# A change to a kernel

A Trainium2 kernel in raw Bass. Each change is traced through the code before it is run; then its result is given, and at the end why.

## The inputs

The reference program's inputs, by name, type and shape:

~~~text
x: float32 [3125, 128]
src: int32 [103125]
dst: int32 [103125]
edge_attr_4: float32 [103125, 4]
edge_attr_8: float32 [103125, 8]
edge_type_32: int32 [103125]
edge_weight1: float32 [103125, 1]
node_vec1: float32 [3125, 1]
L0_gnn_w_lin1_s: float32 [32, 32]
L0_gnn_w_lin1_v: float32 [32, 32]
L0_gnn_fc_w1: float32 [8, 64]
L0_gnn_fc_w2: float32 [64, 128]
L0_gnn_w_lin2_s: float32 [64, 32]
L0_gnn_w_lin2_v: float32 [64, 32]
L1_gnn_weight: float32 [8, 128, 128]
L1_gnn_w_comp: float32 [32, 8]
L1_gnn_bias_param: float32 [128]
~~~

## The kernel

This version passes the check below. Parts that the changes do not touch are left out, as marked.

~~~python
import concourse.bass as bass
from concourse import mybir
from contextlib import ExitStack
FP32 = mybir.dt.float32
BF16 = mybir.dt.bfloat16
I32 = mybir.dt.int32
ALU = mybir.AluOpType
ACT = mybir.ActivationFunctionType
AX = mybir.AxisListType
NODES = 3125
FEAT = 128
EDGES = 103125
MUL = 32
HID = 64
BASES = 8
RELS = 32
NB = 125
BLOCKS = NODES // NB
GB = 5
GROUPS = BLOCKS // GB
WIN = 24
HALF = 512
K = HALF // 128
H = 2
TILES = H * K
CHUNK = H * HALF
CHUNKS = -(-EDGES // CHUNK)
TAIL = EDGES - (CHUNKS - 1) * CHUNK
TAIL1 = TAIL - HALF
LAST = CHUNKS - 1
PAIRS = CHUNKS // 2
assert HALF < TAIL < CHUNK and CHUNKS % 2 == 1 and CHUNKS <= 128
WINDOWS = -(-NODES // WIN)
ACC_N = NODES + WIN - 1
COEF = 4
QA = 4
QB = 3
Q = QA + QB
EPS = 1e-5
SILU_NORM = 1.6791767923989418
NUM_NEIGHBORS = 16.0
FC1_SCALE = 8 ** -0.5
LIN2_SCALE = MUL ** -0.5 * SILU_NORM * HID ** -0.5 * NUM_NEIGHBORS ** -0.5 * (2 * MUL) ** -0.5
INV_SQRT3 = 3.0 ** -0.5
PAD_LOW = -1.0
PAD_HIGH = 8192.0
def gnn_two_layers(nc, x, src, dst, ea4, ea8, etype, eweight, lin1_s, lin1_v, fc1, fc2, lin2_s, lin2_v,
                   weight, w_comp, bias, table0, table1, out):
    ctx = ExitStack()
    with ctx:
        def sb(name, shape, dt):
            return ctx.enter_context(nc.sbuf_tensor(name, shape, dt))
        def sem(name):
            return ctx.enter_context(nc.semaphore(name))
        ident = sb("ident", [128, 128], FP32)
# ... lines 56 to 77 left out
        hn = sb("hn", [NB, 2, GB, FEAT], FP32)
        hT = sb("hT", [FEAT, 2, GB, NB], FP32)
        rows_out = sb("rows_out", [NB, 2, GB, FEAT], FP32)
        acc = [sb(f"acc{n}", [FEAT, ACC_N], FP32) for n in range(2)]
        acc_y = sb("acc_y", [FEAT, NODES], FP32)
        src_t = sb("src_t", [128, CHUNKS, TILES], I32)
        rel_t = sb("rel_t", [128, CHUNKS, TILES], FP32)
        ew_t = sb("ew_t", [128, CHUNKS, TILES], FP32)
        et_rows = sb("et_rows", [CHUNKS, CHUNK], BF16)
# ... lines 87 to 95 left out
        general = sb("general", [1, 1], I32)
        ea8_c = sb("ea8_c", [128, 2, H, K * 8], FP32)
        ea4_c = sb("ea4_c", [128, 2, H, K * COEF], FP32)
        idx_c = sb("idx_c", [128, 2, TILES], I32)
        got = sb("got", [128, 2, TILES, FEAT], FP32)
        xT = sb("xT", [TILES * 8, 2, 128], FP32)
        hid = sb("hid", [128, 2, TILES // 2, 128], FP32)
        onehot = sb("onehot", [128, 2, TILES, WIN], FP32)
# ... lines 104 to 110 left out
        src_f = rows[:, 0:1024]
# ... lines 112 to 118 left out
        psum = ctx.enter_context(nc.psum_tensor("psum", [128, 8, 512], FP32))
# ... lines 120 to 130 left out
        cast = sem("cast")
        consts_f = sem("consts_f")
# ... lines 133 to 149 left out
            def __init__(self, n):
                self.stat = sem(f"stat{n}")
                self.aggr = sem(f"aggr{n}")
                self.var = sem(f"var{n}")
                self.root = sem(f"root{n}")
                self.inv = sem(f"inv{n}")
                self.nmr = sem(f"nmr{n}")
                self.normed = sem(f"normed{n}")
                self.stored = [sem(f"stored{n}_0"), sem(f"stored{n}_1")]
        n0, n1 = Norm(0), Norm(1)
        class Pass:
            def __init__(self, n):
                self.idx_ready = sem(f"idx_ready{n}")
                self.gathered = [sem(f"gathered{n}_0"), sem(f"gathered{n}_1")]
                self.onehot = sem(f"onehot{n}")
                self.oc_done = sem(f"oc_done{n}")
                self.agg_done = sem(f"agg_done{n}")
                self.sums_copied = sem(f"sums_copied{n}")
                self.out_done = sem(f"out_done{n}")
                self.acc_done = sem(f"acc_done{n}")
        p0, p1 = Pass(0), Pass(1)
        gather_turn = sem("gather_turn")
# ... lines 172 to 175 left out
        silu_done = sem("silu_done")
        w_done = sem("w_done")
        prod_done = sem("prod_done")
        sel_ready = sem("sel_ready")
        typ_done = sem("typ_done")
        typ1_done = sem("typ1_done")
        cf_done = sem("cf_done")
# ... lines 183 to 190 left out
        N_WEIGHTS = TILES + 2 + 8 + K + 2 + 1
        EARLY_POOL = 5
        AGG0 = 6
        OUT_BANK = 7
        IN_BANKS = ((0, 3), (3, 2))
        def in_bank(bank, n):
            return psum[:, bank, 0:n * 128].rearrange("p (b f) -> p b f", b=n)
        def blocks_of(t, g, n=GB):
            return t.rearrange("(b p) f -> p b f", p=NB)[:, bass.ds(g * GB, n), :]
        def chunks_done(i, r):
            return r * CHUNKS + i + 1
        def slot_uses(slot, m, r):
            return r * (PAIRS + 1 - slot) + m + 1
        def ea_loads(slot, m, r, loads):
            return 16 * (r * (PAIRS + 3 if slot == 0 else PAIRS) + m + loads)
        def pairs_done(m, r):
            return r * (PAIRS + 1) + m + 1
        def pairs(eng, first, body, last):
            first(0, 0, 0)
            first(1, 1, 0)
            with eng.Fori(1, PAIRS) as m:
                for s in range(2):
                    body(m * 2 + s, s, m)
            last(LAST, 0, PAIRS)
        block = ctx.enter_context(nc.Block())
        @block.sync
        def _(sp):
            def load_x(g):
                sp.dma_start(xs[:, g * GB:(g + 1) * GB, :], blocks_of(x, g)).then_inc(x_in[g], 16)
            def load_rows(row, t, arrived):
                full = LAST * CHUNK
                sp.dma_start(row[0:LAST, :], t[0:full].rearrange("(c e) -> c e", e=CHUNK)).then_inc(arrived, 16)
                sp.dma_start(row[LAST:CHUNKS, 0:TAIL], t[full:EDGES].rearrange("(c e) -> c e", c=1)).then_inc(arrived, 16)
# ... lines 224 to 248 left out
            for g in range(K):
                sp.dma_start(wc_bd[RELS * g:RELS * (g + 1), BASES * g:BASES * (g + 1)], w_comp).then_inc(w_in, 16)
            sp.dma_start(w_base[:, 0:4, :], weight[0:4].rearrange("b i o -> i b o")).then_inc(w_in, 16)
            sp.dma_start(w_base[:, 4:8, :], weight[4:8].rearrange("b i o -> i b o")).then_inc(w_in, 16)
            sp.dma_start(bias_c[:, :], bias.rearrange("(f a) -> f a", a=1)).then_inc(w_in, 16)
            for g in range(GROUPS):
                sp.wait_ge(t0_rows, 2 * (g + 1))
                sp.dma_start(blocks_of(table0, g), rows_out[:, g % 2, :, :]).then_inc(n0.stored[g % 2], 16)
            def load(i, s, m, r):
                a8 = ea8[bass.ds(i * CHUNK, CHUNK), :].rearrange("(h p k) c -> p h (k c)", h=H, k=K)
                a4 = ea4[bass.ds(i * CHUNK, CHUNK), :].rearrange("(h p k) c -> p h (k c)", h=H, k=K)
                sp.dma_start(ea8_c[:, s, :, :], a8).then_inc(ea8_in[s], 16)
                sp.dma_start(ea4_c[:, s, :, :], a4).then_inc(ea4_in[s], 16)
            def load_after(i, s, m, r):
                sp.wait_ge(xT_done, chunks_done(i - 2, r))
                sp.wait_ge(p0.oc_done, chunks_done(i - 2, r))
                load(i, s, m, r)
            def load_last(r):
                sp.wait_ge(xT_done, chunks_done(LAST - 2, r))
                sp.wait_ge(p0.oc_done, chunks_done(LAST - 2, r))
                a, b, e = LAST * CHUNK, LAST * CHUNK + HALF, EDGES - EDGES % K
                for t, c, buf, s_in in ((ea8, 8, ea8_c, ea8_in[0]), (ea4, COEF, ea4_c, ea4_in[0])):
                    sp.dma_start(buf[:, 0, 0, :], t[a:b, :].rearrange("(p k) c -> p (k c)", k=K)).then_inc(s_in, 16)
                    sp.dma_start(buf[0:TAIL1 // K, 0, 1, :], t[b:e, :].rearrange("(p k) c -> p (k c)", k=K)).then_inc(s_in, 16)
                    sp.dma_start(buf[TAIL1 // K:TAIL1 // K + 1, 0, 1, 0:(TAIL1 % K) * c],
                                 t[e:EDGES, :].rearrange("(p k) c -> p (k c)", p=1)).then_inc(s_in, 16)
            def load_pass(r):
                load(0, 0, 0, r)
                load(1, 1, 0, r)
                with sp.Fori(1, PAIRS) as m:
                    for s in range(2):
                        load_after(m * 2 + s, s, m, r)
                load_last(r)
            load_pass(0)
            sp.wait_ge(tables, 1)
            many = sp.value_load(general[0:1, 0:1], min_val=0, max_val=1)
            with sp.If(many > 0):
# ... lines 286 to 288 left out
            for g in range(GROUPS):
                sp.wait_ge(n1.normed, (g + 1) * GB)
                sp.dma_start(blocks_of(table1, g), hn[:, g % 2, :, :]).then_inc(n1.stored[g % 2], 16)
            for g in range(GROUPS):
                sp.wait_ge(y_add, 2 * (g + 1))
# ... lines 294 to 297 left out
        def _(pool):
            for n, (row, pad) in enumerate(((src_i, 0), (dst_i, int(PAD_LOW)), (ew_f, 0.0), (et_i, 0))):
                if n:
                    pool.wait_ge(id0, n)
                nc.gpsimd.memset(row[96:CHUNKS, :], pad).then_inc(id0, 1)
            pool.wait_ge(id0, 4)
            nc.gpsimd.memset(lin1[:, :], 0.0).then_inc(zeroed, 1)
            nc.gpsimd.memset(ident[:, :], 0.0).then_inc(zeroed, 1)
            pool.wait_ge(zeroed, 2)
            nc.gpsimd.affine_select(out=ident[:, :], in_=ident[:, :], compare_op=ALU.not_equal, fill=1.0,
                                    base=0, pattern=[[-1, 128]], channel_multiplier=1).then_inc(const, 1)
            pool.wait_ge(src_in, 32)
            nc.gpsimd.tensor_copy(src_f, src_i).then_inc(cast, 1)
            nc.gpsimd.memset(fc1_bd[:, :, :], 0.0).then_inc(zeroed, 1)
            nc.gpsimd.memset(fc2_bd[:, :], 0.0).then_inc(zeroed, 1)
            nc.gpsimd.memset(wc_bd[:, :], 0.0).then_inc(zeroed, 1)
            nc.gpsimd.iota(iota_i[:, :], pattern=[[1, WIN]], base=0, channel_multiplier=0).then_inc(const, 1)
            for g in range(4):
                pool.wait_ge(const, 2 + g)
                nc.gpsimd.iota(rel_i[32 * g:32 * g + 32, :], pattern=[[1, 1]], base=0,
                               channel_multiplier=1).then_inc(const, 1)
            pool.wait_ge(const, 6)
            nc.gpsimd.memset(ones[:, :], 1.0).then_inc(const, 1)
            nc.gpsimd.memset(lin2[:, :, :], 0.0).then_inc(const, 1)
            pool.wait_ge(et_in, 32)
            nc.gpsimd.tensor_copy(et_rows[:, :], et_i).then_inc(cast, 1)
            for a in acc:
                nc.gpsimd.memset(a[:, :], 0.0).then_inc(acc_zero, 1)
            def gather_pass(p, table, r):
                def gather(i, s, m):
                    pool.wait_ge(p.idx_ready, chunks_done(i, r))
                    pool.sem_inc(gather_turn, 1)
                    for t in range(TILES):
                        pool.indirect_dma_start(
                            out=got[:, s, t, :], out_offset=None, in_=table,
                            in_offset=bass.IndirectOffsetOnAxis(ap=idx_c[:, s, t:t + 1], axis=0),
                        ).then_inc(p.gathered[s], 16)
                pairs(pool, gather, gather, gather)
            def both_paths(p, table):
                gather_pass(p, table, 0)
                many = pool.value_load(general[0:1, 0:1], min_val=0, max_val=1)
                with pool.If(many > 0):
                    with pool.Fori(1, WINDOWS) as r:
                        gather_pass(p, table, r)
            pool.wait_ge(n0.stored[0], 16 * 3)
            pool.wait_ge(n0.stored[1], 16 * 2)
            both_paths(p0, table0)
            pool.wait_ge(n1.stored[0], 16 * 3)
            pool.wait_ge(n1.stored[1], 16 * 2)
            both_paths(p1, table1)
        @block.scalar
        def _(act):
            def root(n, g):
                bl = slice(g * GB, (g + 1) * GB)
                act.wait_ge(n.var, g + 1)
                nc.scalar.activation(std[:, bl], var_eps[:, bl], ACT.Sqrt).then_inc(n.root, 1)
            def normalize(n, g):
                act.wait_ge(n.nmr, g + 1)
                for j in range(GB):
                    b = g * GB + j
                    nc.scalar.activation(hn[:, g % 2, j, :], xs[:, b, :], ACT.Relu, bias=nmr[:, b:b + 1],
                                         scale=rstd[:, b:b + 1]).then_inc(n.normed, 1)
            def copy_t0(g):
                act.wait_ge(t0_mm, (g + 1) * GB)
                if g >= 2:
                    act.wait_ge(n0.stored[g % 2], 16 * (g // 2))
                for a, n in IN_BANKS:
                    nc.scalar.activation(rows_out[:, g % 2, a:a + n, :], in_bank(2 + a // 3, n)[0:NB, :, :],
                                         ACT.Copy).then_inc(t0_rows, 1)
            def copy_table(tab, n):
                for h in range(H):
                    act.wait_ge(tr_done, K * (H * n + h + 1))
                    nc.scalar.activation(
                        tab[:, :, K * h:K * (h + 1)].rearrange("p c k -> p k c"),
                        psum[:, 5 + h, 0:K * CHUNKS].rearrange("p (k c) -> p k c", k=K),
                        ACT.Copy).then_inc(tr_copied, 1)
            def take_list(p, i, s):
                nc.scalar.activation(idx_c[:, s, :], src_t[:, bass.ds(i, 1), :].rearrange("p a t -> p (a t)"),
                                     ACT.Copy).then_inc(p.idx_ready, 1)
            def copy_sums(p, n, bank, i, s, r):
                act.wait_ge(p.agg_done, chunks_done(i, r))
                nc.scalar.activation(sums[:, 0:n, s, :, :].rearrange("p n h w -> p h n w"),
                                     psum[:, bank, 0:H * n * WIN].rearrange("p (h n w) -> p h n w", h=H, n=n),
                                     ACT.Copy).then_inc(p.sums_copied, 1)
# ... lines 382 to 400 left out
            def place(q, part, comp, stage, scale):
                rows_ = slice(MUL * part, MUL * (part + 1))
                dst_ = lin2[rows_, q, 0:MUL] if comp is None else lin2[rows_, q, MUL + comp:FEAT:3]
                nc.scalar.activation(dst_, stage[rows_, :], ACT.Copy, scale=scale).then_inc(lin2_ready, 1)
# ... lines 405 to 413 left out
            def hidden(i, s, r):
                act.wait_ge(xT_done, chunks_done(i, r))
                nc.scalar.activation(xT[:, s, :], psum[0:TILES * 8, 0, s * 128:(s + 1) * 128],
                                     ACT.Copy).then_inc(xT_copied, 1)
                act.wait_ge(hid_done, chunks_done(i, r))
                nc.scalar.activation(hid[:, s, :, :], psum[:, 1, :].rearrange("p (v e) -> p v e", e=128),
                                     ACT.Silu, scale=FC1_SCALE).then_inc(silu_done, 1)
# ... lines 421 to 425 left out
                def step(i, s, m, first=False):
                    hidden(i + 1, 1 - s, r)
                    if not first:
                        copy_sums(p0, Q, AGG0, i - 1, 1 - s, r)
                    act.wait_ge(p0.gathered[s], 16 * TILES * slot_uses(s, m, r))
                    act.wait_ge(prod_done, chunks_done(i, r))
                    take_list(p0, i + 2, s)
                def tail():
                    hidden(LAST, 0, r)
                    copy_sums(p0, Q, AGG0, LAST - 2, 0, r)
                    copy_sums(p0, Q, AGG0, LAST - 1, 1, r)
                    copy_sums(p0, Q, AGG0, LAST, 0, r)
# ... lines 438 to 451 left out
            for g in range(GROUPS):
                root(n1, g)
                if g >= 2:
                    act.wait_ge(n1.stored[g % 2], 16 * (g // 2))
                normalize(n1, g)
            def select(i, s):
                nc.scalar.activation(sel_c[:, s, :], ident_bf[0:CHUNKS, bass.ds(i, 1)].to_broadcast([CHUNKS, 32]),
                                     ACT.Copy).then_inc(sel_ready, 1)
            def edge_pass1(r):
                for s in range(2):
                    take_list(p1, s, s)
                    select(s, s)
                def step(i, s, m, first=False):
                    act.wait_ge(typ_done, chunks_done(i, r))
                    select(i + 2, s)
                    act.wait_ge(p1.gathered[s], 16 * TILES * slot_uses(s, m, r))
                    act.wait_ge(p1.agg_done, chunks_done(i, r))
                    take_list(p1, i + 2, s)
                    copy_sums(p1, BASES, 4 + s, i, s, r)
                step(0, 0, 0)
                step(1, 1, 0)
                with act.Fori(1, PAIRS - 1) as m:
                    for s in range(2):
                        step(m * 2 + s, s, m)
                step(LAST - 2, 0, PAIRS - 1)
                copy_sums(p1, BASES, 5, LAST - 1, 1, r)
                copy_sums(p1, BASES, 4, LAST, 0, r)
            edge_pass1(0)
            many = act.value_load(general[0:1, 0:1], min_val=0, max_val=1)
# ... lines 481 to 485 left out
            for g in range(GROUPS):
                cols = slice(g * GB * NB, (g + 1) * GB * NB)
                nc.scalar.activation(acc_y[:, cols], acc[1][:, cols], ACT.Relu, bias=bias_c[:, :]).then_inc(y_relu, 1)
        @block.vector
        def _(dve):
            def statistics(n, g):
                if g:
                    dve.wait_ge(n.aggr, g * GB)
                for j in range(GB):
                    nc.vector.bn_stats(stats[:, j, :], xs[:, g * GB + j, :]).then_inc(n.stat, 1)
                for j in range(GB):
                    dve.wait_ge(n.stat, g * GB + j + 1)
                    nc.vector.bn_aggr(mv[:, g * GB + j, :], stats[:, j, :]).then_inc(n.aggr, 1)
                bl = slice(g * GB, (g + 1) * GB)
                dve.wait_ge(n.aggr, (g + 1) * GB)
                nc.vector.tensor_scalar_add(var_eps[:, bl], mv[:, bl, 1], EPS).then_inc(n.var, 1)
            def factors(n, g):
                bl = slice(g * GB, (g + 1) * GB)
                dve.wait_ge(n.root, g + 1)
                nc.vector.reciprocal(rstd[:, bl], std[:, bl]).then_inc(n.inv, 1)
                dve.wait_ge(n.inv, g + 1)
                nc.vector.scalar_tensor_tensor(out=nmr[:, bl], in0=mv[:, bl, 0], scalar=-1.0, in1=rstd[:, bl],
                                               op0=ALU.mult, op1=ALU.mult).then_inc(n.nmr, 1)
            def copy_hT(g):
                dve.wait_ge(tp_done, (g + 1) * GB)
                if g >= 2:
                    dve.wait_ge(t0_mm, (g - 1) * GB)
                for a, n in IN_BANKS:
                    nc.vector.tensor_copy(hT[:, g % 2, a:a + n, :],
                                          in_bank(a // 3, n)[:, :, 0:NB]).then_inc(hT_copied, 1)
            for g in range(GROUPS):
                dve.wait_ge(x_in[g], 16)
# ... lines 518 to 521 left out
                    copy_hT(g - 2)
            factors(n0, GROUPS - 1)
            copy_hT(GROUPS - 2)
            dve.wait_ge(const, 8)
            nc.vector.tensor_copy(iota_w[:, :], iota_i[:, :]).then_inc(consts_f, 1)
            nc.vector.tensor_copy(rel_id[:, :], rel_i[:, :]).then_inc(consts_f, 1)
            nc.vector.tensor_copy(ident_bf[:, :], ident[:, :]).then_inc(consts_f, 1)
            dve.wait_ge(dst_in, 32)
            nc.vector.tensor_copy(dst_f, dst_i).then_inc(d_step, 1)
# ... lines 531 to 533 left out
            nc.vector.tensor_reduce(dmax[:, :], halves, AX.X, ALU.max).then_inc(d_step, 1)
            nc.vector.tensor_scalar(dst_hi, dst_f, 0.0, PAD_HIGH, ALU.is_lt, ALU.mult).then_inc(d_step, 1)
            dve.wait_ge(d_step, 3)
            nc.vector.tensor_tensor(dst_hi, dst_hi, dst_f, ALU.add).then_inc(d_step, 1)
# ... lines 538 to 565 left out
            def one_hot(p, i, s, r, free):
                if free:
                    dve.wait_ge(p.agg_done, chunks_done(i - 2, r))
                rel = rel_t[:, bass.ds(i, 1), :].rearrange("p a t -> p (a t)").unsqueeze(2)
                nc.vector.tensor_tensor(onehot[:, s, :, :], rel.broadcast_to([128, TILES, WIN]),
                                        iota_w[:, :].unsqueeze(1).broadcast_to([128, TILES, WIN]),
                                        ALU.is_equal).then_inc(p.onehot, 1)
            def spread(p, coefs, n, s, i, r):
                dve.wait_ge(p.onehot, chunks_done(i, r))
                o = oc[:, s, 0:TILES * n * WIN].rearrange("p (t n w) -> p t n w", t=TILES, n=n)
                nc.vector.tensor_tensor(o, coefs.unsqueeze(3).broadcast_to([128, TILES, n, WIN]),
                                        onehot[:, s, :, :].unsqueeze(2).broadcast_to([128, TILES, n, WIN]),
                                        ALU.mult).then_inc(p.oc_done, 1)
            def accumulate(p, a, m, r, slots=2):
                firsts = [dve.value_load(wmin[0:1, bass.ds(m * 2 + s, 1), h:h + 1].rearrange("p a b -> p (a b)"),
                                         min_val=0, max_val=NODES - 1) for s in range(slots) for h in range(H)]
                dve.wait_ge(p.out_done, pairs_done(m, r))
                for n, first in enumerate(firsts):
                    if not (isinstance(m, int) and m == 0 and n == 0 and isinstance(r, int) and r == 0):
                        dve.wait_ge(p.acc_done, (r * CHUNKS + m * 2) * H + n)
                    window = a[:, bass.ds(first, WIN)]
                    nc.vector.tensor_tensor(window, window, psum[:, OUT_BANK, n * WIN:(n + 1) * WIN],
                                            ALU.add).then_inc(p.acc_done, 1)
# ... lines 589 to 615 left out
            def shift_windows(by, done):
                nc.vector.tensor_scalar_add(rel_t[:, :, :], rel_t[:, :, :], float(-by)).then_inc(shifted, 1)
                nc.vector.tensor_scalar_add(wmin_f[:, :, :], wmin_f[:, :, :], float(by)).then_inc(shifted, 1)
# ... lines 619 to 629 left out
            def add_transposed(g, transposed, to, other, added):
                dve.wait_ge(transposed, (g + 1) * GB)
                for a, n in IN_BANKS:
                    bl = slice(g * GB + a, g * GB + a + n)
                    nc.vector.tensor_tensor(to(g, a, n), in_bank(2 * (g % 2) + a // 3, n)[0:NB, :, :], other[:, bl, :],
                                            ALU.add).then_inc(added, 1)
            for g in range(GROUPS):
                add_transposed(g, l0_tp, lambda g, a, n: xs[:, g * GB + a:g * GB + a + n, :], xs, l0_add)
                dve.wait_ge(l0_add, 2 * (g + 1))
                statistics(n1, g)
                if g:
                    factors(n1, g - 1)
            factors(n1, GROUPS - 1)
            def type_rows(i, s, r):
                dve.wait_ge(typ_done, chunks_done(i, r))
                nc.vector.tensor_scalar(typ1[:, s, :], psum[:, 2 * s, 0:H * 128], rel_id[:, :], None,
                                        ALU.is_equal).then_inc(typ1_done, 1)
            def edges1(i, s, m, r, free=True):
                one_hot(p1, i, s, r, free)
                dve.wait_ge(cf_done, chunks_done(i, r))
                cf = psum[:, 1 + 2 * s, 0:TILES * BASES].rearrange("p (t b) -> p t b", b=BASES)
                ew = ew_t[:, bass.ds(i, 1), :].rearrange("p a t -> p (a t)").unsqueeze(2)
                nc.vector.tensor_tensor(coef[:, s, :, :], cf, ew.broadcast_to([128, TILES, BASES]),
                                        ALU.mult).then_inc(coef_done, 1)
                dve.wait_ge(coef_done, chunks_done(i, r))
                spread(p1, coef[:, s, :, :], BASES, s, i, r)
            def edge_pass1(r):
                type_rows(0, 0, r)
                edges1(0, 0, 0, r, False)
                type_rows(1, 1, r)
                edges1(1, 1, 0, r, False)
                type_rows(2, 0, r)
                edges1(2, 0, 1, r)
                type_rows(3, 1, r)
                edges1(3, 1, 1, r)
                type_rows(4, 0, r)
                accumulate(p1, acc[1], 0, r)
                with dve.Fori(2, PAIRS) as m:
                    edges1(m * 2, 0, m, r)
                    type_rows(m * 2 + 1, 1, r)
                    edges1(m * 2 + 1, 1, m, r)
                    type_rows(m * 2 + 2, 0, r)
                    accumulate(p1, acc[1], m - 1, r)
                edges1(LAST, 0, PAIRS, r)
                accumulate(p1, acc[1], PAIRS - 1, r)
                accumulate(p1, acc[1], PAIRS, r, 1)
                dve.wait_ge(p1.acc_done, H * chunks_done(LAST, r))
            edge_pass1(0)
            many = dve.value_load(general[0:1, 0:1], min_val=0, max_val=1)
            with dve.If(many > 0):
                with dve.Fori(1, WINDOWS) as r:
                    shift_windows(-WIN, None)
                    dve.wait_ge(shifted, 3 * (WINDOWS - 1) + r * 3 - 1)
                    nc.vector.tensor_copy(wmin[:, :, :], wmin_f[:, :, :]).then_inc(shifted, 1)
                    dve.wait_ge(shifted, 3 * (WINDOWS - 1) + r * 3)
                    nc.vector.tensor_scalar_add(narrow[0:1, :], narrow[0:1, :], 0.0).then_inc(tables1, 1)
                    edge_pass1(r)
# ... lines 687 to 692 left out
        def _(pe):
# ... lines 694 to 708 left out
            def count_wide():
                pe.wait_ge(d_step, 8)
                nc.tensor.matmul(psum[:, 7, 0:1], ones[0:CHUNKS, :], nwide[:, :], start=True, stop=True)\
                    .then_inc(cnt_done, 1)
# ... lines 713 to 736 left out
            def turn_attributes(i, s, m, r, loads=1):
                pe.wait_ge(ea8_in[s], ea_loads(s, m, r, loads))
                pe.sem_inc(turn_turn, 1)
                nc.tensor.transpose(psum[0:TILES * 8, 0, s * 128:(s + 1) * 128],
                                    ea8_c[:, s, :, :].rearrange("p h c -> p (h c)"), ident[:, :]).then_inc(xT_done, 1)
            def hidden(i, s, r):
                pe.wait_ge(xT_copied, chunks_done(i, r))
                for v in range(TILES // 2):
                    last = nc.tensor.matmul(psum[:, 1, v * 128:(v + 1) * 128], fc1_bd[:, v, :], xT[:, s, :],
                                            start=True, stop=True)
                last.then_inc(hid_done, 1)
# ... lines 748 to 769 left out
            def outputs(p, n, w, m, r, slots=2):
                pe.wait_ge(p.sums_copied, r * CHUNKS + m * 2 + slots)
                if not (isinstance(m, int) and m == 0):
                    pe.wait_ge(p.acc_done, (r * CHUNKS + m * 2) * H)
                for q in range(n):
                    last = nc.tensor.matmul(psum[:, OUT_BANK, 0:slots * H * WIN], w[:, q, :],
                                            sums[:, q, 0:slots, :, :].rearrange("p s h w -> p (s h w)"),
                                            start=(q == 0), stop=(q == n - 1))
                last.then_inc(p.out_done, 1)
# ... lines 779 to 788 left out
                def even(m):
                    turn_attributes(m * 2 + 1, 1, m, r)
                    edge_weights(m * 2, 0, r, True)
                    hidden(m * 2 + 1, 1, r)
                    sums0(m * 2 - 1, 1, r, True)
                def odd(m, loads=1):
                    turn_attributes(m * 2 + 2, 0, m + 1, r, loads)
                    edge_weights(m * 2 + 1, 1, r, True)
                    outputs(p0, Q, lin2, m - 1, r)
                    hidden(m * 2 + 2, 0, r)
                    sums0(m * 2, 0, r, True)
# ... lines 800 to 830 left out
            def spread_types(i, s, r):
                pe.wait_ge(sel_ready, chunks_done(i, r))
                for k in range(K):
                    last = nc.tensor.matmul(psum[32 * k:32 * k + 32, 2 * s, 0:H * 128], sel_c[:, s, :],
                                            et_rows[:, k:CHUNK:K], start=True, stop=True)
                last.then_inc(typ_done, 1)
            def coefficients(i, s, r):
                pe.wait_ge(typ1_done, chunks_done(i, r))
                for h in range(H):
                    last = nc.tensor.matmul(psum[:, 1 + 2 * s, 32 * h:32 * (h + 1)],
                                            typ1[:, s, 128 * h:128 * (h + 1)], wc_bd[:, :], start=True, stop=True)
                last.then_inc(cf_done, 1)
            def sums1(i, s, m, r, free):
                pe.wait_ge(p1.gathered[s], 16 * TILES * slot_uses(s, m, r))
                pe.wait_ge(p1.oc_done, chunks_done(i, r))
                if free:
                    pe.wait_ge(p1.sums_copied, chunks_done(i - 2, r))
                n = BASES * WIN
                for h in range(H):
                    for k in range(K):
                        t = h * K + k
                        last = nc.tensor.matmul(psum[:, 4 + s, h * n:(h + 1) * n], got[:, s, t, :],
                                                oc[:, s, t * n:(t + 1) * n], start=(k == 0), stop=(k == K - 1))
                last.then_inc(p1.agg_done, 1)
            def edge_pass1(r):
                spread_types(0, 0, r)
                spread_types(1, 1, r)
                coefficients(0, 0, r)
                spread_types(2, 0, r)
                coefficients(1, 1, r)
                sums1(0, 0, 0, r, False)
                def even(m, free=True):
                    spread_types(m * 2 + 1, 1, r)
                    coefficients(m * 2, 0, r)
                    sums1(m * 2 - 1, 1, m - 1, r, free)
                def odd(m):
                    spread_types(m * 2 + 2, 0, r)
                    coefficients(m * 2 + 1, 1, r)
                    outputs(p1, BASES, w_base, m - 1, r)
                    sums1(m * 2, 0, m, r, True)
                even(1, False)
                odd(1)
                with pe.Fori(2, PAIRS) as m:
                    even(m)
                    odd(m)
                coefficients(LAST, 0, r)
                sums1(LAST - 1, 1, PAIRS - 1, r, True)
                outputs(p1, BASES, w_base, PAIRS - 1, r)
                sums1(LAST, 0, PAIRS, r, True)
                outputs(p1, BASES, w_base, PAIRS, r, 1)
            edge_pass1(0)
            many = pe.value_load(general[0:1, 0:1], min_val=0, max_val=1)
# ... lines 883 to 889 left out
_INS = ["x", "src", "dst", "edge_attr_4", "edge_attr_8", "edge_type_32", "edge_weight1", "L0_gnn_w_lin1_s",
        "L0_gnn_w_lin1_v", "L0_gnn_fc_w1", "L0_gnn_fc_w2", "L0_gnn_w_lin2_s", "L0_gnn_w_lin2_v",
        "L1_gnn_weight", "L1_gnn_w_comp", "L1_gnn_bias_param"]
def kernel(**inputs):
# ... lines 894 to 897 left out
    arrays, args = {}, []
    for name in _INS:
# ... lines 900 to 903 left out
        args.append(nc.dram_tensor(f"in_{name}", a.shape, mybir.dt.from_np(a.dtype), kind="ExternalInput").ap())
    for name in ("table0", "table1"):
        args.append(nc.dram_tensor(name, [NODES, FEAT], FP32, kind="Internal").ap())
    args.append(nc.dram_tensor("out_0", [NODES, FEAT], FP32, kind="ExternalOutput").ap())
    gnn_two_layers(nc, *args)
    r = _run(nc, [arrays], core_ids=[0])
    return r.results[0]["out_0"]
~~~

## The check

Each version is built for the chip and then run in the instruction-level simulator with its race detector on. The run must end, and the outputs must be finite and agree with the reference within bounds. A version can fail by a data race, a semaphore race, a deadlock, NaN or inf, wrong values, a read of memory that it has not written, or a refusal by the build. The simulator fills memory that was never written with NaN and refuses most reads of bytes that still belong to an earlier tile.

## Change 1, to the kernel above

~~~diff
--- before.py
+++ after.py
@@ -3,6 +3,7 @@
 from contextlib import ExitStack
 FP32 = mybir.dt.float32
 BF16 = mybir.dt.bfloat16
+FP16 = mybir.dt.float16
 I32 = mybir.dt.int32
 ALU = mybir.AluOpType
 ACT = mybir.ActivationFunctionType
@@ -36,6 +37,13 @@
 QA = 4
 QB = 3
 Q = QA + QB
+PICK_T = TILES - 1
+PICK_SCALE = 4096.0
+MID_NODE = NODES // 2
+PICK_HALVES = ((0, 13), (13, BLOCKS))
+assert PICK_SCALE * FEAT ** 0.5 < 65504 and MID_NODE < 2048
+GOT = 4
+QUADS = CHUNKS // GOT
 EPS = 1e-5
 SILU_NORM = 1.6791767923989418
 NUM_NEIGHBORS = 16.0
@@ -45,7 +53,7 @@
 PAD_LOW = -1.0
 PAD_HIGH = 8192.0
 def gnn_two_layers(nc, x, src, dst, ea4, ea8, etype, eweight, lin1_s, lin1_v, fc1, fc2, lin2_s, lin2_v,
-                   weight, w_comp, bias, table0, table1, out):
+                   weight, w_comp, bias, table0, table1, src_row, out):
     ctx = ExitStack()
     with ctx:
         def sb(name, shape, dt):
@@ -80,6 +88,14 @@
         rows_out = sb("rows_out", [NB, 2, GB, FEAT], FP32)
         acc = [sb(f"acc{n}", [FEAT, ACC_N], FP32) for n in range(2)]
         acc_y = sb("acc_y", [FEAT, NODES], FP32)
+        table_16 = sb("table_16", [NB, BLOCKS, 2, FEAT], FP16)
+        node_id = sb("node_id", [NB, BLOCKS], FP32)
+        node_i = sb("node_i", [NB, BLOCKS], I32)
+        src_16 = sb("src_16", [CHUNKS, 128], FP16)
+        src_b = sb("src_b", [NB, CHUNKS * 128], FP16)
+        is_src = sb("is_src", [NB, BLOCKS, 2 * 128], FP16)
+        pickT = sb("pickT", [FEAT, 2 * 128], FP32)
+        picked = sb("picked", [128, 2, FEAT], FP32)
         src_t = sb("src_t", [128, CHUNKS, TILES], I32)
         rel_t = sb("rel_t", [128, CHUNKS, TILES], FP32)
         ew_t = sb("ew_t", [128, CHUNKS, TILES], FP32)
@@ -96,8 +112,8 @@
         general = sb("general", [1, 1], I32)
         ea8_c = sb("ea8_c", [128, 2, H, K * 8], FP32)
         ea4_c = sb("ea4_c", [128, 2, H, K * COEF], FP32)
-        idx_c = sb("idx_c", [128, 2, TILES], I32)
-        got = sb("got", [128, 2, TILES, FEAT], FP32)
+        idx_c = sb("idx_c", [128, GOT, TILES], I32)
+        got = sb("got", [128, GOT, TILES, FEAT], FP32)
         xT = sb("xT", [TILES * 8, 2, 128], FP32)
         hid = sb("hid", [128, 2, TILES // 2, 128], FP32)
         onehot = sb("onehot", [128, 2, TILES, WIN], FP32)
@@ -160,7 +176,7 @@
         class Pass:
             def __init__(self, n):
                 self.idx_ready = sem(f"idx_ready{n}")
-                self.gathered = [sem(f"gathered{n}_0"), sem(f"gathered{n}_1")]
+                self.gathered = [sem(f"gathered{n}_{s}") for s in range(GOT)]
                 self.onehot = sem(f"onehot{n}")
                 self.oc_done = sem(f"oc_done{n}")
                 self.agg_done = sem(f"agg_done{n}")
@@ -176,6 +192,16 @@
         silu_done = sem("silu_done")
         w_done = sem("w_done")
         prod_done = sem("prod_done")
+        src16_ready = sem("src16_ready")
+        src16_out = sem("src16_out")
+        src_b_in = sem("src_b_in")
+        hi_done = sem("hi_done")
+        lo_done = sem("lo_done")
+        is_src_done = sem("is_src_done")
+        pick_done = sem("pick_done")
+        pickT_copied = sem("pickT_copied")
+        turned = sem("turned")
+        picked_in = sem("picked_in")
         sel_ready = sem("sel_ready")
         typ_done = sem("typ_done")
         typ1_done = sem("typ1_done")
@@ -192,6 +218,7 @@
         EARLY_POOL = 5
         AGG0 = 6
         OUT_BANK = 7
+        PICK_BANK = 6
         IN_BANKS = ((0, 3), (3, 2))
         def in_bank(bank, n):
             return psum[:, bank, 0:n * 128].rearrange("p (b f) -> p b f", b=n)
@@ -203,6 +230,12 @@
             return r * (PAIRS + 1 - slot) + m + 1
         def ea_loads(slot, m, r, loads):
             return 16 * (r * (PAIRS + 3 if slot == 0 else PAIRS) + m + loads)
+        def quad_uses(k, q, r):
+            return r * (QUADS + (k == 0)) + q + 1
+        def tiles_in(k, q, r):
+            return 16 * PICK_T * quad_uses(k, q, r) + (16 * r if k == 0 else 0)
+        def picks(m, r):
+            return r * PAIRS + m + 1
         def pairs_done(m, r):
             return r * (PAIRS + 1) + m + 1
         def pairs(eng, first, body, last):
@@ -251,6 +284,8 @@
             sp.dma_start(w_base[:, 0:4, :], weight[0:4].rearrange("b i o -> i b o")).then_inc(w_in, 16)
             sp.dma_start(w_base[:, 4:8, :], weight[4:8].rearrange("b i o -> i b o")).then_inc(w_in, 16)
             sp.dma_start(bias_c[:, :], bias.rearrange("(f a) -> f a", a=1)).then_inc(w_in, 16)
+            sp.wait_ge(src16_ready, 1)
+            sp.dma_start(src_row.rearrange("(c e) -> c e", e=128), src_16[:, :]).then_inc(src16_out, 16)
             for g in range(GROUPS):
                 sp.wait_ge(t0_rows, 2 * (g + 1))
                 sp.dma_start(blocks_of(table0, g), rows_out[:, g % 2, :, :]).then_inc(n0.stored[g % 2], 16)
@@ -279,6 +314,8 @@
                     for s in range(2):
                         load_after(m * 2 + s, s, m, r)
                 load_last(r)
+            sp.wait_ge(src16_out, 16)
+            sp.dma_start(src_b[:, :], src_row.partition_broadcast(NB)).then_inc(src_b_in, 16)
             load_pass(0)
             sp.wait_ge(tables, 1)
             many = sp.value_load(general[0:1, 0:1], min_val=0, max_val=1)
@@ -319,6 +356,9 @@
             pool.wait_ge(const, 6)
             nc.gpsimd.memset(ones[:, :], 1.0).then_inc(const, 1)
             nc.gpsimd.memset(lin2[:, :, :], 0.0).then_inc(const, 1)
+            nc.gpsimd.tensor_scalar(src_16[:, :], src_f[:, HALF + K - 1:CHUNK:K], float(-MID_NODE), None,
+                                    ALU.add).then_inc(src16_ready, 1)
+            nc.gpsimd.iota(node_i[:, :], pattern=[[NB, BLOCKS]], base=-MID_NODE, channel_multiplier=1).then_inc(cast, 1)
             pool.wait_ge(et_in, 32)
             nc.gpsimd.tensor_copy(et_rows[:, :], et_i).then_inc(cast, 1)
             for a in acc:
@@ -333,18 +373,33 @@
                             in_offset=bass.IndirectOffsetOnAxis(ap=idx_c[:, s, t:t + 1], axis=0),
                         ).then_inc(p.gathered[s], 16)
                 pairs(pool, gather, gather, gather)
-            def both_paths(p, table):
-                gather_pass(p, table, 0)
-                many = pool.value_load(general[0:1, 0:1], min_val=0, max_val=1)
-                with pool.If(many > 0):
-                    with pool.Fori(1, WINDOWS) as r:
-                        gather_pass(p, table, r)
             pool.wait_ge(n0.stored[0], 16 * 3)
             pool.wait_ge(n0.stored[1], 16 * 2)
-            both_paths(p0, table0)
+            gather_pass(p0, table0, 0)
+            many = pool.value_load(general[0:1, 0:1], min_val=0, max_val=1)
+            with pool.If(many > 0):
+                with pool.Fori(1, WINDOWS) as r:
+                    gather_pass(p0, table0, r)
             pool.wait_ge(n1.stored[0], 16 * 3)
             pool.wait_ge(n1.stored[1], 16 * 2)
-            both_paths(p1, table1)
+            def gather_pass1(r):
+                def gather(i, k, tiles):
+                    pool.wait_ge(p1.idx_ready, chunks_done(i, r))
+                    pool.sem_inc(gather_turn, 1)
+                    for t in range(tiles):
+                        pool.indirect_dma_start(
+                            out=got[:, k, t, :], out_offset=None, in_=table1,
+                            in_offset=bass.IndirectOffsetOnAxis(ap=idx_c[:, k, t:t + 1], axis=0),
+                        ).then_inc(p1.gathered[k], 16)
+                with pool.Fori(0, QUADS) as q:
+                    for k in range(GOT):
+                        gather(q * GOT + k, k, PICK_T)
+                gather(LAST, 0, TILES)
+            gather_pass1(0)
+            many = pool.value_load(general[0:1, 0:1], min_val=0, max_val=1)
+            with pool.If(many > 0):
+                with pool.Fori(1, WINDOWS) as r:
+                    gather_pass1(r)
         @block.scalar
         def _(act):
             def root(n, g):
@@ -453,28 +508,52 @@
                 root(n1, g)
                 if g >= 2:
                     act.wait_ge(n1.stored[g % 2], 16 * (g // 2))
+                    act.wait_ge(lo_done, g - 1)
                 normalize(n1, g)
+                act.wait_ge(n1.normed, (g + 1) * GB)
+                nc.scalar.activation(table_16[:, g * GB:(g + 1) * GB, 0, :], hn[:, g % 2, :, :], ACT.Copy,
+                                     scale=PICK_SCALE).then_inc(hi_done, 1)
             def select(i, s):
                 nc.scalar.activation(sel_c[:, s, :], ident_bf[0:CHUNKS, bass.ds(i, 1)].to_broadcast([CHUNKS, 32]),
                                      ACT.Copy).then_inc(sel_ready, 1)
+            def copy_pick(m, r):
+                act.wait_ge(pick_done, picks(m, r) * 2)
+                nc.scalar.activation(pickT[:, :], psum[:, PICK_BANK, 0:256], ACT.Copy,
+                                     scale=1.0 / PICK_SCALE).then_inc(pickT_copied, 1)
+            def copy_turned(m, r):
+                act.wait_ge(turned, picks(m, r))
+                nc.scalar.activation(picked[:, :, :], psum[:, PICK_BANK, 256:512].rearrange("p (s f) -> p s f", s=2),
+                                     ACT.Copy).then_inc(picked_in, 1)
             def edge_pass1(r):
+                for k in range(GOT):
+                    take_list(p1, k, k)
                 for s in range(2):
-                    take_list(p1, s, s)
                     select(s, s)
-                def step(i, s, m, first=False):
-                    act.wait_ge(typ_done, chunks_done(i, r))
-                    select(i + 2, s)
-                    act.wait_ge(p1.gathered[s], 16 * TILES * slot_uses(s, m, r))
-                    act.wait_ge(p1.agg_done, chunks_done(i, r))
-                    take_list(p1, i + 2, s)
+                copy_pick(0, r)
+                def step(i, s, k, q, more=True, sel=True):
+                    if sel:
+                        act.wait_ge(typ_done, chunks_done(i, r))
+                        select(i + 2, s)
+                    if more:
+                        act.wait_ge(p1.gathered[k], tiles_in(k, q, r))
+                        act.wait_ge(p1.agg_done, chunks_done(i, r))
+                        take_list(p1, i + GOT, k)
                     copy_sums(p1, BASES, 4 + s, i, s, r)
-                step(0, 0, 0)
-                step(1, 1, 0)
-                with act.Fori(1, PAIRS - 1) as m:
-                    for s in range(2):
-                        step(m * 2 + s, s, m)
-                step(LAST - 2, 0, PAIRS - 1)
-                copy_sums(p1, BASES, 5, LAST - 1, 1, r)
+                with act.Fori(0, QUADS - 1) as q:
+                    for k in (0, 2):
+                        m = q * 2 + k // 2
+                        copy_turned(m, r)
+                        step(q * GOT + k, 0, k, q)
+                        copy_pick(m + 1, r)
+                        step(q * GOT + k + 1, 1, k + 1, q)
+                q = QUADS - 1
+                copy_turned(PAIRS - 2, r)
+                step(LAST - 4, 0, 0, q)
+                copy_pick(PAIRS - 1, r)
+                step(LAST - 3, 1, 1, q, more=False)
+                copy_turned(PAIRS - 1, r)
+                step(LAST - 2, 0, 2, q, more=False)
+                step(LAST - 1, 1, 3, q, more=False, sel=False)
                 copy_sums(p1, BASES, 4, LAST, 0, r)
             edge_pass1(0)
             many = act.value_load(general[0:1, 0:1], min_val=0, max_val=1)
@@ -522,6 +601,8 @@
                     copy_hT(g - 2)
             factors(n0, GROUPS - 1)
             copy_hT(GROUPS - 2)
+            dve.wait_ge(cast, 2)
+            nc.vector.tensor_copy(node_id[:, :], node_i[:, :]).then_inc(consts_f, 1)
             dve.wait_ge(const, 8)
             nc.vector.tensor_copy(iota_w[:, :], iota_i[:, :]).then_inc(consts_f, 1)
             nc.vector.tensor_copy(rel_id[:, :], rel_i[:, :]).then_inc(consts_f, 1)
@@ -633,17 +714,35 @@
                     bl = slice(g * GB + a, g * GB + a + n)
                     nc.vector.tensor_tensor(to(g, a, n), in_bank(2 * (g % 2) + a // 3, n)[0:NB, :, :], other[:, bl, :],
                                             ALU.add).then_inc(added, 1)
+            def split(g):
+                dve.wait_ge(hi_done, g + 1)
+                bl = slice(g * GB, (g + 1) * GB)
+                nc.vector.scalar_tensor_tensor(out=table_16[:, bl, 1, :], in0=hn[:, g % 2, :, :], scalar=PICK_SCALE,
+                                               in1=table_16[:, bl, 0, :], op0=ALU.mult,
+                                               op1=ALU.subtract).then_inc(lo_done, 1)
             for g in range(GROUPS):
                 add_transposed(g, l0_tp, lambda g, a, n: xs[:, g * GB + a:g * GB + a + n, :], xs, l0_add)
                 dve.wait_ge(l0_add, 2 * (g + 1))
                 statistics(n1, g)
                 if g:
                     factors(n1, g - 1)
+                if g >= 2:
+                    split(g - 2)
             factors(n1, GROUPS - 1)
+            split(GROUPS - 2)
+            split(GROUPS - 1)
             def type_rows(i, s, r):
                 dve.wait_ge(typ_done, chunks_done(i, r))
                 nc.vector.tensor_scalar(typ1[:, s, :], psum[:, 2 * s, 0:H * 128], rel_id[:, :], None,
                                         ALU.is_equal).then_inc(typ1_done, 1)
+            def source_columns(m, n, r, free):
+                if free:
+                    dve.wait_ge(pick_done, (r * PAIRS + m) * 2 + n - 1)
+                first, end = PICK_HALVES[n]
+                for b in range(first, end):
+                    last = nc.vector.tensor_scalar(is_src[:, b, :], src_b[:, bass.ds(m * 256, 256)],
+                                                   node_id[:, b:b + 1], None, ALU.is_equal)
+                last.then_inc(is_src_done, 1)
             def edges1(i, s, m, r, free=True):
                 one_hot(p1, i, s, r, free)
                 dve.wait_ge(cf_done, chunks_done(i, r))
@@ -654,26 +753,34 @@
                 dve.wait_ge(coef_done, chunks_done(i, r))
                 spread(p1, coef[:, s, :, :], BASES, s, i, r)
             def edge_pass1(r):
-                type_rows(0, 0, r)
-                edges1(0, 0, 0, r, False)
-                type_rows(1, 1, r)
-                edges1(1, 1, 0, r, False)
-                type_rows(2, 0, r)
-                edges1(2, 0, 1, r)
-                type_rows(3, 1, r)
-                edges1(3, 1, 1, r)
-                type_rows(4, 0, r)
-                accumulate(p1, acc[1], 0, r)
-                with dve.Fori(2, PAIRS) as m:
+                def pair(m, pick=True):
                     edges1(m * 2, 0, m, r)
                     type_rows(m * 2 + 1, 1, r)
+                    if pick:
+                        source_columns(m + 1, 0, r, True)
                     edges1(m * 2 + 1, 1, m, r)
                     type_rows(m * 2 + 2, 0, r)
+                    if pick:
+                        source_columns(m + 1, 1, r, True)
                     accumulate(p1, acc[1], m - 1, r)
+                type_rows(0, 0, r)
+                type_rows(1, 1, r)
+                source_columns(0, 0, r, False)
+                source_columns(0, 1, r, False)
+                edges1(0, 0, 0, r, False)
+                edges1(1, 1, 0, r, False)
+                source_columns(1, 0, r, True)
+                source_columns(1, 1, r, True)
+                type_rows(2, 0, r)
+                pair(1)
+                with dve.Fori(2, PAIRS - 1) as m:
+                    pair(m)
+                pair(PAIRS - 1, False)
                 edges1(LAST, 0, PAIRS, r)
                 accumulate(p1, acc[1], PAIRS - 1, r)
                 accumulate(p1, acc[1], PAIRS, r, 1)
                 dve.wait_ge(p1.acc_done, H * chunks_done(LAST, r))
+            dve.wait_ge(src_b_in, 16)
             edge_pass1(0)
             many = dve.value_load(general[0:1, 0:1], min_val=0, max_val=1)
             with dve.If(many > 0):
@@ -840,8 +947,12 @@
                     last = nc.tensor.matmul(psum[:, 1 + 2 * s, 32 * h:32 * (h + 1)],
                                             typ1[:, s, 128 * h:128 * (h + 1)], wc_bd[:, :], start=True, stop=True)
                 last.then_inc(cf_done, 1)
-            def sums1(i, s, m, r, free):
-                pe.wait_ge(p1.gathered[s], 16 * TILES * slot_uses(s, m, r))
+            def sums1(i, s, m, k4, q, r, free, last_chunk=False):
+                if last_chunk:
+                    pe.wait_ge(p1.gathered[0], tiles_in(0, QUADS, r) + 16)
+                else:
+                    pe.wait_ge(p1.gathered[k4], tiles_in(k4, q, r))
+                    pe.wait_ge(picked_in, picks(m, r))
                 pe.wait_ge(p1.oc_done, chunks_done(i, r))
                 if free:
                     pe.wait_ge(p1.sums_copied, chunks_done(i - 2, r))
@@ -849,34 +960,67 @@
                 for h in range(H):
                     for k in range(K):
                         t = h * K + k
-                        last = nc.tensor.matmul(psum[:, 4 + s, h * n:(h + 1) * n], got[:, s, t, :],
+                        rows_ = got[:, k4, t, :] if t != PICK_T or last_chunk else picked[:, s, :]
+                        last = nc.tensor.matmul(psum[:, 4 + s, h * n:(h + 1) * n], rows_,
                                                 oc[:, s, t * n:(t + 1) * n], start=(k == 0), stop=(k == K - 1))
                 last.then_inc(p1.agg_done, 1)
+            def pick(m, n, r, free):
+                if free and n == 0:
+                    pe.wait_ge(picked_in, picks(m - 1, r))
+                pe.wait_ge(is_src_done, (r * PAIRS + m) * 2 + n + 1)
+                first, end = PICK_HALVES[n]
+                for b in range(first, end):
+                    for part in range(2):
+                        last = nc.tensor.matmul(psum[:, PICK_BANK, 0:256], table_16[:, b, part, :], is_src[:, b, :],
+                                                start=(b == 0 and part == 0), stop=(b == BLOCKS - 1 and part == 1))
+                last.then_inc(pick_done, 1)
+            def turn_picked(m, r):
+                pe.wait_ge(pickT_copied, picks(m, r))
+                for s in range(2):
+                    last = nc.tensor.transpose(psum[:, PICK_BANK, 256 + 128 * s:256 + 128 * (s + 1)],
+                                               pickT[:, 128 * s:128 * (s + 1)], ident[:, :])
+                last.then_inc(turned, 1)
             def edge_pass1(r):
                 spread_types(0, 0, r)
                 spread_types(1, 1, r)
                 coefficients(0, 0, r)
+                pick(0, 0, r, False)
+                pick(0, 1, r, False)
+                turn_picked(0, r)
                 spread_types(2, 0, r)
                 coefficients(1, 1, r)
-                sums1(0, 0, 0, r, False)
-                def even(m, free=True):
+                pick(1, 0, r, True)
+                sums1(0, 0, 0, 0, 0, r, False)
+                pick(1, 1, r, True)
+                def even(m, k, q, free=True):
                     spread_types(m * 2 + 1, 1, r)
                     coefficients(m * 2, 0, r)
-                    sums1(m * 2 - 1, 1, m - 1, r, free)
-                def odd(m):
+                    sums1(m * 2 - 1, 1, m - 1, (k - 1) % GOT, q - (k == 0), r, free)
+                    turn_picked(m, r)
+                def odd(m, k, q, more=True):
                     spread_types(m * 2 + 2, 0, r)
                     coefficients(m * 2 + 1, 1, r)
                     outputs(p1, BASES, w_base, m - 1, r)
-                    sums1(m * 2, 0, m, r, True)
-                even(1, False)
-                odd(1)
-                with pe.Fori(2, PAIRS) as m:
-                    even(m)
-                    odd(m)
+                    if more:
+                        pick(m + 1, 0, r, True)
+                    sums1(m * 2, 0, m, k, q, r, True)
+                    if more:
+                        pick(m + 1, 1, r, True)
+                even(1, 2, 0, False)
+                odd(1, 2, 0)
+                with pe.Fori(1, QUADS - 1) as q:
+                    for k in (0, 2):
+                        even(q * 2 + k // 2, k, q)
+                        odd(q * 2 + k // 2, k, q)
+                q = QUADS - 1
+                even(PAIRS - 2, 0, q)
+                odd(PAIRS - 2, 0, q)
+                even(PAIRS - 1, 2, q)
+                odd(PAIRS - 1, 2, q, False)
                 coefficients(LAST, 0, r)
-                sums1(LAST - 1, 1, PAIRS - 1, r, True)
+                sums1(LAST - 1, 1, PAIRS - 1, 3, q, r, True)
                 outputs(p1, BASES, w_base, PAIRS - 1, r)
-                sums1(LAST, 0, PAIRS, r, True)
+                sums1(LAST, 0, PAIRS, 0, QUADS, r, True, True)
                 outputs(p1, BASES, w_base, PAIRS, r, 1)
             edge_pass1(0)
             many = pe.value_load(general[0:1, 0:1], min_val=0, max_val=1)
@@ -904,6 +1048,7 @@
         args.append(nc.dram_tensor(f"in_{name}", a.shape, mybir.dt.from_np(a.dtype), kind="ExternalInput").ap())
     for name in ("table0", "table1"):
         args.append(nc.dram_tensor(name, [NODES, FEAT], FP32, kind="Internal").ap())
+    args.append(nc.dram_tensor("src_row", [CHUNKS * 128], FP16, kind="Internal").ap())
     args.append(nc.dram_tensor("out_0", [NODES, FEAT], FP32, kind="ExternalOutput").ap())
     gnn_two_layers(nc, *args)
     r = _run(nc, [arrays], core_ids=[0])
~~~

### Trace

1. Hunks in order.
 - Constants: FP16, PICK_T=7, PICK_SCALE, MID_NODE=1562, PICK_HALVES, GOT=4, QUADS=25. New argument `src_row`.
 - Buffers: table_16, node_id, node_i, src_16, src_b, is_src, pickT, picked; idx_c and got go to four slots.
 - Semaphores: `gathered` has four per pass, plus ten new ones. PICK_BANK=6. Helpers quad_uses, tiles_in, picks.
 - SP: stores src_16 to `src_row`, later broadcasts it to src_b.
 - Pool: src_16, node_i (a new `cast` increment), and a layer 1 gather of 7 tiles.
 - ACT: table_16 high part, copy_pick, copy_turned, new step order.
 - DVE: node_id (a new `consts_f` increment), split, source_columns, new pass order.
 - PE: pick, turn_picked, sums1 with `picked`. Host: the DRAM tensor.

2. Sizes and indices. CHUNKS=101, LAST=100, PAIRS=50. Tile 7 is h=1, k=3, so lane p is edge 512+4p+3 of its chunk. `src_f[:, HALF + K - 1:CHUNK:K]` is 515, 519, ..., 1023: 128 values, matching. `bass.ds(m * 256, 256)` covers chunks 2m and 2m+1, and `picked[:, s, :]` takes them by parity. Node ids less 1562 run from -1562 to 1562, exact in fp16. node_i = 125b + p - 1562, matching `"(b p) f"` with p=NB.

3. Space. About 61 KiB per partition is added (src_b 25,856 bytes, table_16 and is_src 12,800 each, got 8,192, the rest small). Several old buffers are left out, so the total cannot be formed.

4. Is src_f complete when Pool reads it for src_16? Its copy increments `cast`, and no `cast` wait follows. The waits `pool.wait_ge(const, 2 + g)` and `pool.wait_ge(const, 6)` do follow, on later Pool instructions. The Trainium skill's GPSIMD page warns that neighbouring Pool instructions are not a barrier between cores; here both use the same partitions, hence the same cores, and those waits lie between. The padded rows are set by `row[96:CHUNKS, :]`. Closed.

5. Shifted counts. node_i makes `cast` 2, so et_rows becomes 3. `dve.wait_ge(cast, 2)` for node_id is right. Any older wait for et_rows at 2 is unseen. Printed facts: et_rows is read only by `spread_types`, in layer 1; Pool issues layer 0's gathers after that copy and the `acc_zero` increments, and layer 1 follows those gathers through `sel_ready`. Likewise `consts_f` is one higher, with ident_bf now fourth; its printed reader is ACT's `select`, after `n1.nmr`, which DVE raises far later in its strict FIFO. The lines that hold the older waits are left out.

6. src_b. SP waits `src16_ready`, stores, then waits `src16_out` at 16 before the broadcast reads DRAM, so the DMA ordering warning is met. Pool raises `src16_ready` before its own wait on `et_in`, so the printed lines show no cycle. DVE waits `src_b_in` before the pass.

7. table_16. ACT waits `n1.normed` (g+1)*5, writes the high part, raises hi_done. DVE split(g) waits hi_done g+1 and writes the low part. ACT at g>=2 waits lo_done g-1, so split(g-2) has read the hn slot about to be rewritten. Cycle? At g=2 DVE does statistics(2), factors(1) (root from ACT's g=1), then split(0). From DVE, ACT needs only that, then factors(2) from DVE's next trip. At g=4, lo_done 3 is split(2), in DVE trip 4. The tail does factors(4), split(3), split(4). It advances. The range holds: 4096*sqrt(128) is about 46,341, below 65,504. High plus low keep about 22 bits, and one-hot products are exact.

8. Gather counts. Slots 1 to 3 get 25 chunks of 7 DMAs; slot 0 gets 25*7+8=183 per pass. tiles_in(0,0,0)=112; tiles_in(0,25,0)+16=2928=16*183, right for LAST. For r=1, q=0: 16*7*27+16=3040=2928+112. Right. ACT rewrites idx_c slot k for i+4 only after `gathered[k]` and `agg_done(i)`, so neither list nor rows are overwritten early. Lists: 0..3, then i+4 up to 99 in the loop, and 100 in step(96): 101. Selects: 2 plus i=0..98, also 101.

9. First trips across engines. PE: spreads 0 and 1, coefficients 0, pick(0,0), pick(0,1) (is_src_done 1 and 2, which DVE gives before edges1), turn_picked(0) after ACT's copy_pick(0). ACT then runs copy_turned(0) and step(0), whose select(2) frees spread 2. coefficients(1) has typ1_done 2 and gives cf_done 2 for DVE's edges1(1). DVE then gives is_src_done 3 and 4. PE does pick(1,0), sums1(0), pick(1,1). ACT's step(0) meets agg_done 1, copy_pick(1) meets pick_done 4, step(1) selects 3, and even(1) goes on to sums1(1) and turn_picked(1). No wait points backwards.

10. Middle trip, m=2, q=1. even(2,0,1) calls sums1(3,1,1,3,0): slot 3, quad 0, right. DVE pair(2) supplies source_columns(3,0) before edges1(5), and (3,1) before accumulate(1); PE needs them as pick(3,0) before sums1(4) and pick(3,1) after. ACT copy_pick(3) follows step(4), which needs only sums1(4). Consistent.

11. Last trips. The PE loop ends at q=23, m=47; even/odd 48 and 49 follow, with no pick after 49. DVE pair(48) makes columns 49; pair(49, False) makes none. ACT: copy_turned(48), step(96), copy_pick(49), step(97), copy_turned(49), step(98), step(99). sums1(99) uses slot 3, quad 24; LAST uses got slot 0 with all eight tiles. Fifty picks, fifty turns.

12. Reuse of is_src. source_columns(m,0) waits pick_done 2m-1, the end of pick(m-1,0); (m,1) waits 2m. Each half is free. `last.then_inc(is_src_done, 1)` speaks for 13 or 12 DVE instructions; the skill's tensor page calls the DVE queue strict FIFO, and the increment sits on the final producer.

13. Bank 6. The PSUM page says a start clears written bits over the whole bank. Could a turn clear an open pick? PE issues pick(m,0), sums1 (banks 4 or 5), pick(m,1), and turn_picked(m) only later, so nothing else writes bank 6 between the halves. Turns write columns 256 to 511 after `pickT_copied`; pick(m+1,0) waits `picked_in` of m, so ACT's reads never meet PE's writes.

14. `picked` and `pickT`. copy_turned(m) follows copy_sums of chunk 2m-1, which waits its agg_done, so both old slots are consumed. copy_pick(m+1) follows copy_turned(m), which waited `turned`. Operands: fp16 by fp16 matmul into fp32 with 125 rows; fp32 transpose with `ident`; fp32 pointer scalar; no Pool access to PSUM.

15. No fault follows from the printed lines. The riskiest new access is the rewrite of bank 6 by pick(m+1,0), closed by `pe.wait_ge(picked_in, picks(m - 1, r))`. Left over are the unformed space total and the shifted `cast` and `consts_f` counts in unseen waits. The forecast is a pass.

Verdict before the run: it passes the check (chance of passing: 80 in 100).

### Result

The version passed the check.

## Why change 1 passed

A near version failed with a semaphore race:

~~~text
SemaphoreRace: The program ends on core 0 but no engine of the core is ordered after these semaphore increments. Wait for each on core 0 before the program ends (a plain Pool drain also waits for Pool's own DMAs):
  semaphore $185 src_b_in: SP (I-111) (incremented it to 16)
~~~

From that version to this one:

~~~diff
--- before.py
+++ after.py
@@ -781,4 +781,5 @@
                 accumulate(p1, acc[1], PAIRS, r, 1)
                 dve.wait_ge(p1.acc_done, H * chunks_done(LAST, r))
+            dve.wait_ge(src_b_in, 16)
             edge_pass1(0)
             many = dve.value_load(general[0:1, 0:1], min_val=0, max_val=1)
~~~

One place that breaks, as the near version shows, is the handover of `src_b`. SP fills it with `sp.dma_start(src_b[:, :], src_row.partition_broadcast(NB)).then_inc(src_b_in, 16)`, and DVE reads it in `source_columns` as `src_b[:, bass.ds(m * 256, 256)]`. The line that keeps it right is `dve.wait_ge(src_b_in, 16)`, placed before `edge_pass1(0)`. One wait serves every later window pass, because `src_b` is written once.

The near version differs only by lacking that line. Its message names `src_b_in`, incremented to 16 by SP, and says that no engine is ordered after the increment when the program ends. The deciding rule comes from the message: some engine must be ordered after every DMA's increment before the end. The DMA skill page gives the data side: only the full 16 means that the data has landed.

No other printed line waits on `src_b_in`. The message reports the semaphore only. It reports no stale read of `src_b`. SP issues the broadcast before `load_pass(0)`, long before layer 1.

On a chip. No chip run of this version is shown, and a pass in the simulator leaves that open.

The trace in hindsight. Step 6 decided it: "DVE waits `src_b_in` before the pass", the very line whose absence failed the near version. It used that line for the data only and did not note that it also covers the end of the program. Step 15 ranked the bank 6 rewrite as riskiest; the near run shows that the wait on `src_b_in` is needed, and does not test bank 6. Recounted and right: 183 gathers on slot 0, 2928 and 3040, 101 lists and 101 selects, fifty picks and turns, about 61 KiB added. The pass settles, for the checker, the unformed space total of step 3 and the shifted `cast` and `consts_f` counts of step 5, both of which rested on left-out lines.

To carry over. When a change adds a DMA with its own completion semaphore, find the wait for the full 16 on the engine that reads the destination, and check that some engine is ordered after that increment before the program ends.
